# A change to a kernel

A Trainium2 kernel in Tile. Each change is traced through the code before it is run; then its result is given, and at the end why.

## The inputs

From the reference program:

~~~python
kernel_name = 'mk_prb_d1_jaxref_r4_87b623'
~~~

The reference program's inputs, by name, type and shape:

~~~text
L0_attn_x: float32 [16, 512, 256]
L0_attn_Wq: float32 [256, 256]
L0_attn_bq: float32 [256]
L0_attn_Wk: float32 [256, 256]
L0_attn_bk: float32 [256]
L0_attn_Wv: float32 [256, 256]
L0_attn_bv: float32 [256]
L0_attn_Wo: float32 [256, 256]
L0_attn_bo: float32 [256]
L0_ffn_gate_w: float32 [8, 256]
L0_ffn_beta: float32 [8]
L0_ffn_gate_proj_w: float32 [8, 256, 512]
L0_ffn_up_proj_w: float32 [8, 256, 512]
L0_ffn_down_proj_w: float32 [8, 512, 256]
L0_ffn_shared_gate_w: float32 [1, 256, 512]
L0_ffn_shared_up_w: float32 [1, 256, 512]
L0_ffn_shared_down_w: float32 [1, 512, 256]
~~~

## The kernel

This version passes the check below.

~~~python
from contextlib import ExitStack
import concourse.bass as bass
import concourse.tile as tile
from concourse import mybir
from concourse.bass import ts
from concourse.masks import make_identity
from concourse._compat import with_exitstack
FP = mybir.dt.float32
I32 = mybir.dt.int32
AF = mybir.ActivationFunctionType
ALU = mybir.AluOpType
AX = mybir.AxisListType
B, S, D = 16, 512, 256
NH, DK = 16, 16
DA = DK + 1
E, M = 8, 512
P = 128
NT = S // P
TT = B * NT
KC = D // P
MC = M // P
NB = 2 * TT + E - 1
SCALE = 1.0 / DK**0.5
MASKED = -10000.0
FAR = -1.0e30
EVERY = 1.0e-9
EPS = 1.0e-5
LOW = -3.0e38
@with_exitstack
def block_kernel(ctx: ExitStack, tc: tile.TileContext, a: dict, out: bass.AP):
    nc = tc.nc
    PSUM = bass.MemoryType.PSUM
    const = ctx.enter_context(tc.tile_pool(name="const", bufs=1))
    xp = ctx.enter_context(tc.tile_pool(name="xp", bufs=2))
    one = ctx.enter_context(tc.tile_pool(name="one", bufs=1))
    two = ctx.enter_context(tc.tile_pool(name="two", bufs=2))
    three = ctx.enter_context(tc.tile_pool(name="three", bufs=3))
    dram = ctx.enter_context(tc.tile_pool(name="dram", bufs=1, space=bass.MemoryType.DRAM))
    ps_a = ctx.enter_context(tc.tile_pool(name="ps_a", bufs=5, space=PSUM))
    ps_b = ctx.enter_context(tc.tile_pool(name="ps_b", bufs=3, space=PSUM))
    def bank_a():
        return ps_a.tile([P, 512], FP, tag="a", name="a")
    def bank_b():
        return ps_b.tile([P, 512], FP, tag="b", name="b")
    xn_d = dram.tile([TT * P, D], FP, tag="xn_d", name="xn_d")
    xT_d = dram.tile([B, P, KC, S], FP, tag="xT_d", name="xT_d")
    acc_d = dram.tile([TT * P, D], FP, tag="acc_d", name="acc_d")
    y_d = dram.tile([NB * P, D], FP, tag="y_d", name="y_d")
    by_tile = lambda d, b: d[b * S : (b + 1) * S].rearrange("(t p) d -> p t d", p=P)
    def load_x(b):
        x_sb = xp.tile([P, NT, D], FP, tag="x", name="x_sb")
        nc.sync.dma_start(out=x_sb, in_=a["x"][b].rearrange("(t p) d -> p t d", p=P))
        return x_sb
    def load(name, shape, src):
        t = const.tile(shape, FP, tag=name, name=name)
        nc.sync.dma_start(out=t, in_=src)
        return t
    x_first = load_x(0)
    gw = load("gw", [P, KC, E], a["wv"][:, NH * DA :].rearrange("(c p) n -> p c n", p=P))
    beta = load("beta", [P, E], a["beta"].partition_broadcast(P))
    ident = const.tile([P, P], FP, tag="ident", name="ident")
    make_identity(nc, ident)
    ones = const.tile([P, P], FP, tag="ones", name="ones")
    nc.gpsimd.memset(ones, 1.0)
    masked = const.tile([P, 1], FP, tag="masked", name="masked")
    nc.gpsimd.memset(masked, MASKED)
    window = const.tile([P, 2, P], FP, tag="window", name="window")
    nc.gpsimd.memset(window, 0.0)
    nc.gpsimd.affine_select(
        out=window[:, 0], in_=window[:, 0], compare_op=ALU.is_ge, fill=FAR,
        base=0, pattern=[[1, P]], channel_multiplier=-1,
    )
    nc.gpsimd.affine_select(
        out=window[:, 1], in_=window[:, 1], compare_op=ALU.is_ge, fill=FAR,
        base=0, pattern=[[-1, P]], channel_multiplier=1,
    )
    out_prev = const.tile([P, P], FP, tag="out_prev", name="out_prev")
    nc.gpsimd.memset(out_prev, 1.0)
    nc.gpsimd.affine_select(
        out=out_prev, in_=out_prev, compare_op=ALU.is_gt, fill=0.0,
        base=0, pattern=[[1, P]], channel_multiplier=-1,
    )
    out_own = const.tile([P, P], FP, tag="out_own", name="out_own")
    nc.gpsimd.memset(out_own, 1.0)
    nc.gpsimd.affine_select(
        out=out_own, in_=out_own, compare_op=ALU.is_gt, fill=0.0,
        base=0, pattern=[[-1, P]], channel_multiplier=1,
    )
    def count(name, pattern, n, by=0, base=0):
        t = const.tile([P, n], FP, tag=name, name=name)
        nc.gpsimd.iota(
            t, pattern=pattern, base=base, channel_multiplier=by,
            allow_small_or_imprecise_dtypes=True,
        )
        return t
    lane = count("lane", [[1, P]], P)
    block_no = count("block_no", [[1, NB]], NB)
    token_no = count("token_no", [[P, TT]], TT, by=1)
    last_first = count("last_first", [[-1, E]], E, base=E)
    logits = const.tile([P, TT, E], FP, tag="logits", name="logits")
    def norm(b, x_sb):
        st = two.tile([P, NT, 6], FP, tag="st", name="st")
        mv = two.tile([P, NT, 2], FP, tag="mv", name="mv")
        for t in range(NT):
            nc.vector.bn_stats(st[:, t], x_sb[:, t])
        for t in range(NT):
            nc.vector.bn_aggr(mv[:, t], st[:, t])
        var = two.tile([P, NT], FP, tag="var", name="var")
        nc.vector.tensor_scalar_add(var, mv[:, :, 1], EPS)
        root = two.tile([P, NT], FP, tag="root", name="root")
        nc.scalar.activation(root, var, AF.Sqrt)
        rstd = two.tile([P, NT], FP, tag="rstd", name="rstd")
        nc.vector.reciprocal(rstd, root)
        yy = two.tile([P, NT], FP, tag="yy", name="yy")
        nc.vector.tensor_mul(yy, rstd, rstd)
        nc.vector.tensor_mul(yy, yy, var)
        nc.vector.tensor_scalar(yy, yy, -0.5, 1.5, ALU.mult, ALU.add)
        nc.vector.tensor_mul(rstd, rstd, yy)
        xn = two.tile([P, NT, D], FP, tag="h", name="xn")
        for t in range(NT):
            nc.vector.tensor_scalar(
                xn[:, t], x_sb[:, t], mv[:, t, 0:1], rstd[:, t : t + 1],
                ALU.subtract, ALU.mult,
            )
        nc.sync.dma_start(out=by_tile(xn_d, b), in_=xn)
        xT = one.tile([P, KC, S], FP, tag=("qT", "ctxT")[b % 2], name="xT")
        for c in range(KC):
            tp = bank_a()
            for t in range(NT):
                nc.tensor.transpose(tp[:, ts(t, P)], xn[:, t, ts(c, P)], ident)
            nc.scalar.copy(xT[:, c], tp)
        nc.sync.dma_start(out=xT_d[b], in_=xT)
        pl = bank_b()
        for t in range(NT):
            for c in range(KC):
                nc.tensor.matmul(
                    pl[:, ts(t, E)], lhsT=xT[:, c, ts(t, P)], rhs=gw[:, c],
                    start=c == 0, stop=c == KC - 1,
                )
        nc.vector.tensor_copy(
            logits[:, ts(b, NT)], pl[:, : NT * E].rearrange("p (t e) -> p t e", t=NT)
        )
    x_next = x_first
    for b in range(B):
        x_sb, x_next = x_next, load_x(b + 1) if b + 1 < B else None
        norm(b, x_sb)
    wq = load("wq", [P, KC, D], a["wq"].rearrange("(c p) n -> p c n", p=P))
    wk = load("wk", [P, KC, 4, P], a["wk"].rearrange("(c p) g n -> p c g n", p=P))
    wv = load("wv", [P, KC, NH * DA], a["wv"][:, : NH * DA].rearrange("(c p) n -> p c n", p=P))
    bq = load("bq", [P, 2], a["bq"])
    bk = load("bk", [P, 4], a["bk"])
    bv = load("bv", [P, NH * DA], a["bv"].partition_broadcast(P))
    bo = load("bo", [P, D], a["bo"].partition_broadcast(P))
    wo = load("wo", [P, KC, D], a["wo"].rearrange("(c p) n -> p c n", p=P))
    wg = const.tile([P, E + 1, KC, M], FP, tag="wg", name="wg")
    wu = const.tile([P, E + 1, KC, M], FP, tag="wu", name="wu")
    wd = const.tile([P, E + 1, MC, D], FP, tag="wd", name="wd")
    for e in [E, *range(E)]:
        g, u, d = (
            (a["sg"][0], a["su"][0], a["sd"][0])
            if e == E
            else (a["gp"][e], a["up"][e], a["dp"][e])
        )
        nc.sync.dma_start(out=wg[:, e], in_=g.rearrange("(c p) m -> p c m", p=P))
        nc.sync.dma_start(out=wu[:, e], in_=u.rearrange("(c p) m -> p c m", p=P))
        nc.sync.dma_start(out=wd[:, e], in_=d.rearrange("(c p) n -> p c n", p=P))
    slots = const.tile([P, TT, 2], I32, tag="slots", name="slots")
    prob = const.tile([P, 2, TT], FP, tag="prob", name="prob")
    expert = const.tile([P, NB], I32, tag="expert", name="expert")
    source = const.tile([P, NB], I32, tag="source", name="source")
    def wide(t):
        return t.unsqueeze(2).to_broadcast([P, TT, E])
    def every(t):
        return t.unsqueeze(1).to_broadcast([P, TT, E])
    def route():
        pair = lambda tag: two.tile([P, 2, TT, E], FP, tag=tag, name="r_pair")
        flat_of = lambda tag, n: two.tile([P, n], FP, tag=tag, name="r_flat")
        area, hots = pair("h"), pair("h")
        score, work = area[:, 0], area[:, 1]
        nc.vector.tensor_tensor(score, logits, every(beta), ALU.add)
        pick = []
        chosen = one.tile([P, 2, TT], FP, tag="r_chosen", name="r_chosen")
        best = one.tile([P, TT], FP, tag="r_best", name="r_best")
        for k in range(2):
            nc.vector.tensor_reduce(best, score, AX.X, ALU.max)
            nc.vector.tensor_tensor(work, score, wide(best), ALU.is_equal)
            nc.vector.tensor_tensor(work, work, every(last_first), ALU.mult)
            nc.vector.tensor_reduce(best, work, AX.X, ALU.max)
            hot = hots[:, k]
            nc.vector.tensor_tensor(hot, every(last_first), wide(best), ALU.is_equal)
            nc.vector.tensor_tensor(work, hot, logits, ALU.mult)
            nc.vector.tensor_reduce(chosen[:, k], work, AX.X, ALU.add)
            if k == 0:
                nc.vector.scalar_tensor_tensor(score, hot, LOW, score, ALU.mult, ALU.add)
            pick.append(hot)
            yield
        nc.scalar.activation(prob, chosen, AF.Exp, scale=-1.0)
        nc.vector.tensor_scalar_add(prob, prob, 1.0)
        nc.vector.reciprocal(prob, prob)
        flat = flat_of("hr", TT * E)
        both = flat.rearrange("p (t e) -> p t e", e=E)
        nc.vector.tensor_tensor(both, pick[0], pick[1], ALU.add)
        before, total = bank_a(), bank_a()
        nc.tensor.matmul(before, lhsT=out_prev, rhs=flat, start=True, stop=True)
        nc.tensor.matmul(total, lhsT=ones, rhs=flat, start=True, stop=True)
        yield
        per = flat_of("hr", E * TT)
        nc.vector.tensor_copy(
            per.rearrange("p (e t) -> p t e", e=E), total.rearrange("p (t e) -> p t e", e=E)
        )
        upto = flat_of("tc", E * TT)
        nc.vector.tensor_tensor_scan(
            upto, ones[:, 0:1].to_broadcast([P, E * TT]), per, 0.0, ALU.mult, ALU.add
        )
        by_expert = upto.rearrange("p (e t) -> p e t", e=E)
        ends = one.tile([P, 2, E], FP, tag="r_ends", name="r_ends")
        nc.vector.tensor_copy(ends[:, 0], by_expert[:, :, TT - 1])
        each = one.tile([P, E], FP, tag="r_each", name="r_each")
        nc.vector.tensor_copy(each, ends[:, 0])
        nc.vector.tensor_tensor(each[:, 1:], ends[:, 0, 1:], ends[:, 0, : E - 1], ALU.subtract)
        whole = one.tile([P, E], I32, tag="r_whole", name="r_whole")
        nc.vector.tensor_scalar_add(each, each, float(P - 1))
        nc.vector.tensor_copy(whole, each)
        nc.vector.tensor_scalar(
            whole, whole, 7, 7, ALU.logical_shift_right, ALU.logical_shift_left
        )
        nc.vector.tensor_copy(each, whole)
        nc.vector.tensor_tensor_scan(
            ends[:, 1], ones[:, 0:1].to_broadcast([P, E]), each, 0.0, ALU.mult, ALU.add
        )
        yield
        nc.vector.tensor_tensor(upto, upto, per, ALU.subtract)
        base = by_expert
        nc.vector.tensor_tensor(each[:, 1:], ends[:, 1, : E - 1], ends[:, 0, : E - 1], ALU.subtract)
        nc.vector.tensor_tensor(
            base[:, 1:], base[:, 1:],
            each[:, 1:].unsqueeze(2).to_broadcast([P, E - 1, TT]), ALU.add,
        )
        place = flat_of("hr", TT * E).rearrange("p (t e) -> p t e", e=E)
        nc.vector.tensor_tensor(
            place, before.rearrange("p (t e) -> p t e", e=E),
            base.rearrange("p e t -> p t e"), ALU.add,
        )
        slot = one.tile([P, 2, TT], FP, tag="r_slot", name="r_slot")
        for k in range(2):
            nc.vector.tensor_tensor(work, pick[k], place, ALU.mult)
            nc.vector.tensor_reduce(slot[:, k], work, AX.X, ALU.add)
        yield
        nc.vector.tensor_copy(slots, slot.rearrange("p k t -> p t k"))
        part = one.tile([P, 2, TT, 2], I32, tag="r_part", name="r_part")
        nc.vector.tensor_single_scalar(part[:, 0], slots, 7, op=ALU.logical_shift_right)
        nc.vector.tensor_single_scalar(part[:, 1], slots, P - 1, op=ALU.bitwise_and)
        where = one.tile([P, 2, TT, 2], FP, tag="r_where", name="r_where")
        nc.vector.tensor_copy(where, part)
        done = two.tile([P, NB, E], FP, tag="h", name="r_done")
        first = one.tile([P, NB], FP, tag="r_first", name="r_first")
        nc.vector.tensor_scalar_mul(first, block_no, float(P))
        nc.vector.tensor_tensor(
            done, ends[:, 1].unsqueeze(1).to_broadcast([P, NB, E]),
            first.unsqueeze(2).to_broadcast([P, NB, E]), ALU.is_le,
        )
        nc.vector.tensor_reduce(first, done, AX.X, ALU.add)
        nc.vector.tensor_scalar_min(first, first, float(E - 1))
        nc.vector.tensor_copy(expert, first)
        yield
        found = bank_b()
        for t in range(TT):
            for k in range(2):
                hot_l = three.tile([P, P], FP, tag="xg", name="hot_l")
                nc.vector.tensor_scalar(
                    hot_l, lane, where[:, 1, t, k : k + 1], None, ALU.is_equal
                )
                hot_b = three.tile([P, NB], FP, tag="y", name="hot_b")
                nc.vector.tensor_scalar(
                    hot_b, block_no, where[:, 0, t, k : k + 1], token_no[:, t : t + 1],
                    ALU.is_equal, ALU.mult,
                )
                nc.tensor.matmul(
                    found[:, :NB], lhsT=hot_l, rhs=hot_b,
                    start=t == 0 and k == 0, stop=t == TT - 1 and k == 1,
                )
            if t % 2:
                yield
        nc.vector.tensor_copy(source, found[:, :NB])
    def project(b, into):
        xT = one.tile([P, KC, S], FP, tag="xT", name="xT")
        nc.sync.dma_start(out=xT, in_=xT_d[b])
        qT = one.tile([P, 2, S], FP, tag="qT", name="qT")
        kT = one.tile([P, 2, 2, S], FP, tag="kT", name="kT")
        for i in range(6):
            pp = bank_a()
            for c in range(KC):
                w = wq[:, c, ts(i, P)] if i < 2 else wk[:, c, i - 2]
                nc.tensor.matmul(pp, lhsT=w, rhs=xT[:, c], start=c == 0, stop=c == KC - 1)
            if i < 2:
                nc.vector.tensor_scalar_add(qT[:, i], pp, bq[:, i : i + 1])
            else:
                j = i - 2
                nc.scalar.activation(
                    kT[:, j // 2, j % 2], pp, AF.Identity, bias=bk[:, j : j + 1]
                )
            yield
        v = one.tile([P, NT, NH * DA], FP, tag="v", name="v")
        for t in range(NT):
            pv = bank_b()
            n = NH * DA
            for c in range(KC):
                nc.tensor.matmul(
                    pv[:, :n], lhsT=xT[:, c, ts(t, P)], rhs=wv[:, c],
                    start=c == 0, stop=c == KC - 1,
                )
            nc.vector.tensor_tensor(v[:, t], pv[:, :n], bv, ALU.add)
        yield
        pall = bank_b()
        for t in range(NT):
            nc.tensor.matmul(
                pall[:, : NH * DA], lhsT=ones, rhs=v[:, t], start=t == 0, stop=t == NT - 1
            )
        vall = one.tile([P, NH, DA], FP, tag="vall", name="vall")
        nc.scalar.mul(vall.rearrange("p h d -> p (h d)"), pall[:, : NH * DA], EVERY)
        into.update(xT=xT, qT=qT, kT=kT, v=v, vall=vall)
        yield
    def attention(w):
        qT, kT, v, vall = w["qT"], w["kT"], w["v"], w["vall"]
        ctxT = one.tile([P, KC, S], FP, tag="ctxT", name="ctxT")
        av, nmax, probs, probsT = {}, {}, {}, {}
        def scores(t, i):
            c, rows = i // 4, slice(32 * (i % 4), 32 * (i % 4) + 32)
            n0 = 0 if t else 1
            nk = (2 - n0) * P
            keys = slice((t - 1 + n0) * P, (t + 1) * P)
            if i == 0:
                nmax[t] = two.tile([P, NH], FP, tag="nmax", name="nmax")
            ps = bank_a().rearrange("p (s k) -> p s k", s=2)[:, :, :nk]
            nc.tensor.matmul(
                ps, lhsT=qT[rows, c, ts(t, P)], rhs=kT[rows, c, :, keys],
                start=True, stop=True,
            )
            pr = three.tile([P, 2, 2 * P], FP, tag="probs", name="probs")
            mask = window[:, n0:].rearrange("p a k -> p (a k)")
            for s in range(2):
                h = 2 * i + s
                nc.vector.tensor_tensor_reduce(
                    out=pr[:, s, :nk], in0=ps[:, s], in1=mask, scale=-SCALE,
                    scalar=-MASKED, op0=ALU.add, op1=ALU.min,
                    accum_out=nmax[t][:, h : h + 1],
                )
                nc.scalar.activation(
                    pr[:, s, :nk], pr[:, s, :nk], AF.Exp,
                    bias=nmax[t][:, h : h + 1], scale=-1.0,
                )
            probs[t, i] = pr
        def turn(t, i):
            nb = 2 if t else 1
            pr = probs.pop((t, i))
            tp = bank_a()
            for s in range(2):
                for k in range(nb):
                    nc.tensor.transpose(
                        tp[:, ts(s * nb + k, P)], pr[:, s, ts(k, P)], ident
                    )
            pT = three.tile([P, 4, P], FP, tag="probsT", name="probsT")
            to, n = pT.rearrange("p a q -> p (a q)"), 2 * nb * P
            if i % 2:
                nc.vector.tensor_copy(to[:, :n], tp[:, :n])
            else:
                nc.scalar.copy(to[:, :n], tp[:, :n])
            probsT[t, i] = pT
        def values(t, i):
            nb = 2 if t else 1
            if i == 0:
                av[t] = bank_b()
            pT = probsT.pop((t, i))
            for s in range(2):
                h = 2 * i + s
                for k in range(nb):
                    nc.tensor.matmul(
                        av[t][:, ts(h, DA)], lhsT=pT[:, s * nb + k],
                        rhs=v[:, t - nb + 1 + k, ts(h, DA)],
                        start=k == 0, stop=k == nb - 1,
                    )
        def finish(t):
            po = bank_b()
            for k in range(NT):
                w = out_own if k == t else out_prev if k == t - 1 else ones
                nc.tensor.matmul(
                    po[:, : NH * DA], lhsT=w, rhs=v[:, k], start=k == 0, stop=k == NT - 1
                )
            far = two.tile([P, NH], FP, tag="far", name="far")
            nc.scalar.activation(far, nmax[t], AF.Exp, bias=masked)
            tot = two.tile([P, NH, DA], FP, tag="tc", name="tot")
            nc.vector.tensor_tensor(
                tot, po[:, : NH * DA].rearrange("p (h d) -> p h d", h=NH),
                far.unsqueeze(2).to_broadcast([P, NH, DA]), ALU.mult,
            )
            nc.vector.tensor_tensor(
                tot, av.pop(t)[:, : NH * DA].rearrange("p (h d) -> p h d", h=NH), tot, ALU.add
            )
            rden = two.tile([P, NH], FP, tag="rden", name="rden")
            nc.vector.reciprocal(rden, tot[:, :, DK])
            cx = two.tile([P, NH, DK], FP, tag="cx", name="cx")
            nc.vector.tensor_tensor(
                cx, tot[:, :, :DK], rden.unsqueeze(2).to_broadcast([P, NH, DK]), ALU.mult
            )
            nc.vector.tensor_tensor(cx, cx, vall[:, :, :DK], ALU.add)
            return cx
        def turn_ctx(t, cx):
            tp = bank_b()
            flat = cx.rearrange("p h d -> p (h d)")
            for c in range(KC):
                nc.tensor.transpose(tp[:, ts(c, P)], flat[:, ts(c, P)], ident)
            nc.vector.tensor_copy(
                ctxT[:, :, ts(t, P)], tp[:, : KC * P].rearrange("p (c q) -> p c q", c=KC)
            )
        units = [(t, i) for t in range(NT) for i in range(NH // 2)]
        later = {}
        for u in range(len(units) + 7):
            if u < len(units):
                scores(*units[u])
            if 0 <= u - 2 < len(units):
                turn(*units[u - 2])
            if 0 <= u - 3 < len(units):
                t, i = units[u - 3]
                values(t, i)
                if i == NH // 2 - 1:
                    later[u + 3] = (t, finish(t))
            if u in later:
                turn_ctx(*later.pop(u))
            yield
        assert not later
        w["ctxT"] = ctxT
    def gated(h, pg, pu):
        nc.scalar.activation(h, pg, AF.Tanh, scale=0.5)
        nc.vector.scalar_tensor_tensor(h, h, 1.0, pg, ALU.add, ALU.mult)
        nc.vector.scalar_tensor_tensor(h, h, 0.5, pu, ALU.mult, ALU.mult)
    def shared(b, w):
        xT, ctxT = w["xT"], w["ctxT"]
        acc = load_x(b)
        nc.gpsimd.tensor_tensor(
            acc, acc, bo.unsqueeze(1).to_broadcast([P, NT, D]), ALU.add
        )
        halves = [two.tile([P, MC // 2, S], FP, tag="h", name="h") for _ in range(2)]
        h = [halves[m // 2][:, m % 2] for m in range(MC)]
        for m in range(MC):
            pg, pu = bank_a(), bank_a()
            for wt, ps in ((wg, pg), (wu, pu)):
                for c in range(KC):
                    nc.tensor.matmul(
                        ps, lhsT=wt[:, E, c, ts(m, P)], rhs=xT[:, c],
                        start=c == 0, stop=c == KC - 1,
                    )
            gated(h[m], pg, pu)
            yield
        for t in range(NT):
            po = bank_b()
            parts = [(ctxT[:, c, ts(t, P)], wo[:, c]) for c in range(KC)]
            parts += [(h[m][:, ts(t, P)], wd[:, E, m]) for m in range(MC)]
            for n, (l, r) in enumerate(parts):
                nc.tensor.matmul(
                    po[:, :D], lhsT=l, rhs=r, start=n == 0, stop=n == len(parts) - 1
                )
            nc.vector.tensor_tensor(acc[:, t], po[:, :D], acc[:, t], ALU.add)
            yield
        nc.sync.dma_start(out=by_tile(acc_d, b), in_=acc)
    def experts():
        gathered, turned, made, made_T = {}, {}, {}, {}
        def gather(i):
            g = three.tile([P, D], FP, tag="xg", name="xg")
            nc.gpsimd.indirect_dma_start(
                out=g, out_offset=None, in_=xn_d,
                in_offset=bass.IndirectOffsetOnAxis(ap=source[:, i : i + 1], axis=0),
            )
            gathered[i] = g
        def turn(i):
            g = gathered.pop(i)
            tp = bank_b()
            for c in range(KC):
                nc.tensor.transpose(tp[:, ts(c, P)], g[:, ts(c, P)], ident)
            gT = two.tile([P, KC, P], FP, tag="xgT", name="xgT")
            nc.scalar.copy(gT.rearrange("p c q -> p (c q)"), tp[:, : KC * P])
            turned[i] = gT
        number = {}
        def hidden(i):
            e = nc.tensor.value_load(expert[0:1, i : i + 1], min_val=0, max_val=E - 1)
            number[i] = e
            gT = turned.pop(i)
            pg, pu = bank_a(), bank_a()
            for wt, ps in ((wg, pg), (wu, pu)):
                for c in range(KC):
                    nc.tensor.matmul(
                        ps, lhsT=gT[:, c],
                        rhs=wt[:, bass.ds(e, 1), c].rearrange("p o m -> p (o m)"),
                        start=c == 0, stop=c == KC - 1,
                    )
            h = two.tile([P, M], FP, tag="hr", name="hr")
            gated(h, pg, pu)
            made[i] = h
        def turn_hidden(i):
            h = made.pop(i)
            tp = bank_a()
            for m in range(MC):
                nc.tensor.transpose(tp[:, ts(m, P)], h[:, ts(m, P)], ident)
            hT = one.tile([P, M], FP, tag="hrT", name="hrT")
            if i % 2:
                nc.vector.tensor_copy(hT, tp)
            else:
                nc.scalar.copy(hT, tp)
            made_T[i] = hT
        def down(i):
            hT, e = made_T.pop(i), number.pop(i)
            po = bank_b()
            for m in range(MC):
                nc.tensor.matmul(
                    po[:, :D], lhsT=hT[:, ts(m, P)],
                    rhs=wd[:, bass.ds(e, 1), m].rearrange("p o n -> p (o n)"),
                    start=m == 0, stop=m == MC - 1,
                )
            y = three.tile([P, D], FP, tag="y", name="y")
            nc.scalar.copy(y, po[:, :D])
            nc.sync.dma_start(out=y_d[ts(i, P)], in_=y)
        for i in range(2):
            gather(i)
        turn(0)
        for i in range(NB + 2):
            if i + 2 < NB:
                gather(i + 2)
            if i < NB:
                hidden(i)
            if i + 1 < NB:
                turn(i + 1)
            if 0 <= i - 1 < NB:
                turn_hidden(i - 1)
            if 0 <= i - 2 < NB:
                down(i - 2)
            yield
    def combine(b):
        acc = xp.tile([P, NT, D], FP, tag="x", name="x_sb")
        nc.sync.dma_start(out=acc, in_=by_tile(acc_d, b))
        for t in range(NT):
            for k in range(2):
                y = three.tile([P, D], FP, tag="y", name="yg")
                n = b * NT + t
                nc.gpsimd.indirect_dma_start(
                    out=y, out_offset=None, in_=y_d,
                    in_offset=bass.IndirectOffsetOnAxis(ap=slots[:, n, k : k + 1], axis=0),
                )
                nc.vector.scalar_tensor_tensor(
                    acc[:, t], y, prob[:, k, n : n + 1], acc[:, t], ALU.mult, ALU.add
                )
            yield
        nc.sync.dma_start(out=out[b].rearrange("(t p) d -> p t d", p=P), in_=acc)
    def sequences():
        for b in range(B):
            w = {}
            yield from project(b, w)
            yield from attention(w)
            yield from shared(b, w)
            ended[0] = b + 1
    def beside():
        yield from route()
        yield from experts()
        pace[0] = 0.5
        for b in range(B):
            while ended[0] <= b:
                yield
            yield from combine(b)
    ended = [0]
    main, side = sequences(), beside()
    pace = [0.21]
    owed = 0.0
    for n, _ in enumerate(main):
        owed += 0.7 if n < 55 else pace[0]
        while owed >= 1:
            owed -= 1
            next(side, None)
    for _ in side:
        pass
def _laid_out(i):
    import numpy as np
    f = np.float32
    heads = lambda w: np.asarray(w).T.reshape(D, NH, DK)
    wk = np.zeros((D, 2, 2, 4, 2, DK), f)
    bk = np.zeros((2, 2, 4, 2, DK), f)
    k_w = heads(i["L0_attn_Wk"]).reshape(D, 2, 4, 2, DK)
    k_b = np.asarray(i["L0_attn_bk"]).reshape(2, 4, 2, DK)
    for s in range(2):
        wk[:, :, s, :, s] = k_w[:, :, :, s]
        bk[:, s, :, s] = k_b[:, :, s]
    wv = np.zeros((D, NH, DA), f)
    wv[:, :, :DK] = heads(i["L0_attn_Wv"])
    bv = np.ones((NH, DA), f)
    bv[:, :DK] = np.asarray(i["L0_attn_bv"]).reshape(NH, DK)
    return {
        "x": i["L0_attn_x"],
        "wq": np.asarray(i["L0_attn_Wq"]).T,
        "bq": np.asarray(i["L0_attn_bq"]).reshape(2, P).T,
        "wk": wk.reshape(D, 4, P),
        "bk": bk.reshape(4, P).T,
        "wv": np.concatenate(
            [wv.reshape(D, NH * DA), np.asarray(i["L0_ffn_gate_w"]).T], axis=1
        ),
        "bv": bv.reshape(NH * DA),
        "wo": np.asarray(i["L0_attn_Wo"]).T,
        "bo": i["L0_attn_bo"],
        "beta": i["L0_ffn_beta"],
        "gp": i["L0_ffn_gate_proj_w"],
        "up": i["L0_ffn_up_proj_w"],
        "dp": i["L0_ffn_down_proj_w"],
        "sg": i["L0_ffn_shared_gate_w"],
        "su": i["L0_ffn_shared_up_w"],
        "sd": i["L0_ffn_shared_down_w"],
    }
def kernel(**inputs):
    import numpy as np
    import concourse.bacc as bacc
    from concourse.bass_utils import run_bass_kernel_spmd
    nc = bacc.Bacc("TRN2", target_bir_lowering=False, num_devices=1)
    arrays, args = {}, {}
    for name, value in _laid_out(inputs).items():
        v = np.ascontiguousarray(value)
        arrays[f"in_{name}"] = v
        args[name] = nc.dram_tensor(
            f"in_{name}", v.shape, mybir.dt.from_np(v.dtype), kind="ExternalInput"
        ).ap()
    out = nc.dram_tensor("out_0", (B, S, D), FP, kind="ExternalOutput").ap()
    with tile.TileContext(nc) as tc:
        block_kernel(tc, args, out)
    r = run_bass_kernel_spmd(nc, [arrays], core_ids=[0])
    return r.results[0]["out_0"]
~~~

## The check

Each version is built for the chip and then run in the instruction-level simulator with its race detector on. The run must end, and the outputs must be finite and agree with the reference within bounds. A version can fail by a data race, a semaphore race, a deadlock, NaN or inf, wrong values, a read of memory that it has not written, or a refusal by the build. The simulator fills memory that was never written with NaN and refuses most reads of bytes that still belong to an earlier tile. Tile gives a tile its slot at its first write; tiles of one tag take their slots in the order in which the code first writes them, while other ready work may be reordered; a deadlock over slots is found when the kernel is built.

## Change 1, to the kernel above

~~~diff
--- before.py
+++ after.py
@@ -26,6 +26,7 @@
 EVERY = 1.0e-9
 EPS = 1.0e-5
 LOW = -3.0e38
+EARLY = 4
 @with_exitstack
 def block_kernel(ctx: ExitStack, tc: tile.TileContext, a: dict, out: bass.AP):
     nc = tc.nc
@@ -140,10 +141,14 @@
         nc.vector.tensor_copy(
             logits[:, ts(b, NT)], pl[:, : NT * E].rearrange("p (t e) -> p t e", t=NT)
         )
-    x_next = x_first
-    for b in range(B):
-        x_sb, x_next = x_next, load_x(b + 1) if b + 1 < B else None
-        norm(b, x_sb)
+    def norms():
+        x_next = x_first
+        for b in range(B):
+            x_sb, x_next = x_next, load_x(b + 1) if b + 1 < B else None
+            norm(b, x_sb)
+            if b == 0:
+                load_expert(E)
+            yield
     wq = load("wq", [P, KC, D], a["wq"].rearrange("(c p) n -> p c n", p=P))
     wk = load("wk", [P, KC, 4, P], a["wk"].rearrange("(c p) g n -> p c g n", p=P))
     wv = load("wv", [P, KC, NH * DA], a["wv"][:, : NH * DA].rearrange("(c p) n -> p c n", p=P))
@@ -155,7 +160,7 @@
     wg = const.tile([P, E + 1, KC, M], FP, tag="wg", name="wg")
     wu = const.tile([P, E + 1, KC, M], FP, tag="wu", name="wu")
     wd = const.tile([P, E + 1, MC, D], FP, tag="wd", name="wd")
-    for e in [E, *range(E)]:
+    def load_expert(e):
         g, u, d = (
             (a["sg"][0], a["su"][0], a["sd"][0])
             if e == E
@@ -283,8 +288,7 @@
                 yield
         nc.vector.tensor_copy(source, found[:, :NB])
     def project(b, into):
-        xT = one.tile([P, KC, S], FP, tag="xT", name="xT")
-        nc.sync.dma_start(out=xT, in_=xT_d[b])
+        xT = load_turned(b)
         qT = one.tile([P, 2, S], FP, tag="qT", name="qT")
         kT = one.tile([P, 2, 2, S], FP, tag="kT", name="kT")
         for i in range(6):
@@ -433,12 +437,7 @@
         nc.scalar.activation(h, pg, AF.Tanh, scale=0.5)
         nc.vector.scalar_tensor_tensor(h, h, 1.0, pg, ALU.add, ALU.mult)
         nc.vector.scalar_tensor_tensor(h, h, 0.5, pu, ALU.mult, ALU.mult)
-    def shared(b, w):
-        xT, ctxT = w["xT"], w["ctxT"]
-        acc = load_x(b)
-        nc.gpsimd.tensor_tensor(
-            acc, acc, bo.unsqueeze(1).to_broadcast([P, NT, D]), ALU.add
-        )
+    def gate_up(xT):
         halves = [two.tile([P, MC // 2, S], FP, tag="h", name="h") for _ in range(2)]
         h = [halves[m // 2][:, m % 2] for m in range(MC)]
         for m in range(MC):
@@ -451,19 +450,43 @@
                     )
             gated(h[m], pg, pu)
             yield
-        for t in range(NT):
-            po = bank_b()
-            parts = [(ctxT[:, c, ts(t, P)], wo[:, c]) for c in range(KC)]
-            parts += [(h[m][:, ts(t, P)], wd[:, E, m]) for m in range(MC)]
-            for n, (l, r) in enumerate(parts):
-                nc.tensor.matmul(
-                    po[:, :D], lhsT=l, rhs=r, start=n == 0, stop=n == len(parts) - 1
-                )
-            nc.vector.tensor_tensor(acc[:, t], po[:, :D], acc[:, t], ALU.add)
+        return h
+    def add_product(acc, t, parts):
+        po = bank_b()
+        for n, (l, r) in enumerate(parts):
+            nc.tensor.matmul(
+                po[:, :D], lhsT=l, rhs=r, start=n == 0, stop=n == len(parts) - 1
+            )
+        nc.vector.tensor_tensor(acc[:, t], po[:, :D], acc[:, t], ALU.add)
+    def load_turned(b):
+        xT = one.tile([P, KC, S], FP, tag="xT", name="xT")
+        nc.sync.dma_start(out=xT, in_=xT_d[b])
+        return xT
+    def load_sums(b):
+        acc = xp.tile([P, NT, D], FP, tag="x", name="x_sb")
+        nc.sync.dma_start(out=acc, in_=by_tile(acc_d, b))
+        return acc
+    def load_residual(b):
+        acc = load_x(b)
+        nc.gpsimd.tensor_tensor(
+            acc, acc, bo.unsqueeze(1).to_broadcast([P, NT, D]), ALU.add
+        )
+        return acc
+    def early(b):
+        xT, acc = load_turned(b), load_residual(b)
+        h = yield from gate_up(xT)
+        for t in range(NT):
+            add_product(acc, t, [(h[m][:, ts(t, P)], wd[:, E, m]) for m in range(MC)])
             yield
         nc.sync.dma_start(out=by_tile(acc_d, b), in_=acc)
+    def output(b, w):
+        ctxT = w["ctxT"]
+        acc = load_sums(b) if b < EARLY else load_residual(b)
+        for t in range(NT):
+            add_product(acc, t, [(ctxT[:, c, ts(t, P)], wo[:, c]) for c in range(KC)])
+        nc.sync.dma_start(out=by_tile(acc_d, b), in_=acc)
     def experts():
-        gathered, turned, made, made_T = {}, {}, {}, {}
+        gathered, turned, hidden, made, made_T = {}, {}, {}, {}, {}
         def gather(i):
             g = three.tile([P, D], FP, tag="xg", name="xg")
             nc.gpsimd.indirect_dma_start(
@@ -480,20 +503,21 @@
             nc.scalar.copy(gT.rearrange("p c q -> p (c q)"), tp[:, : KC * P])
             turned[i] = gT
         number = {}
-        def hidden(i):
-            e = nc.tensor.value_load(expert[0:1, i : i + 1], min_val=0, max_val=E - 1)
-            number[i] = e
-            gT = turned.pop(i)
-            pg, pu = bank_a(), bank_a()
-            for wt, ps in ((wg, pg), (wu, pu)):
-                for c in range(KC):
-                    nc.tensor.matmul(
-                        ps, lhsT=gT[:, c],
-                        rhs=wt[:, bass.ds(e, 1), c].rearrange("p o m -> p (o m)"),
-                        start=c == 0, stop=c == KC - 1,
-                    )
+        def half_hidden(i, wt, c):
+            if i not in number:
+                number[i] = nc.tensor.value_load(
+                    expert[0:1, i : i + 1], min_val=0, max_val=E - 1
+                )
+                hidden[i] = bank_a(), bank_a()
+            nc.tensor.matmul(
+                hidden[i][wt is wu], lhsT=turned[i][:, c],
+                rhs=wt[:, bass.ds(number[i], 1), c].rearrange("p o m -> p (o m)"),
+                start=c == 0, stop=c == KC - 1,
+            )
+        def gate(i):
+            turned.pop(i)
             h = two.tile([P, M], FP, tag="hr", name="hr")
-            gated(h, pg, pu)
+            gated(h, *hidden.pop(i))
             made[i] = h
         def turn_hidden(i):
             h = made.pop(i)
@@ -506,72 +530,113 @@
             else:
                 nc.scalar.copy(hT, tp)
             made_T[i] = hT
-        def down(i):
-            hT, e = made_T.pop(i), number.pop(i)
-            po = bank_b()
-            for m in range(MC):
+        def half_down(i, half):
+            if half == 0:
+                sums[i] = bank_b()
+            po, e = sums[i], number[i]
+            for m in range(half * MC // 2, (half + 1) * MC // 2):
                 nc.tensor.matmul(
-                    po[:, :D], lhsT=hT[:, ts(m, P)],
+                    po[:, :D], lhsT=made_T[i][:, ts(m, P)],
                     rhs=wd[:, bass.ds(e, 1), m].rearrange("p o n -> p (o n)"),
                     start=m == 0, stop=m == MC - 1,
                 )
-            y = three.tile([P, D], FP, tag="y", name="y")
-            nc.scalar.copy(y, po[:, :D])
-            nc.sync.dma_start(out=y_d[ts(i, P)], in_=y)
+            if half == 1:
+                y = three.tile([P, D], FP, tag="y", name="y")
+                nc.scalar.copy(y, sums.pop(i)[:, :D])
+                nc.sync.dma_start(out=y_d[ts(i, P)], in_=y)
+                del made_T[i], number[i]
+        sums = {}
         for i in range(2):
             gather(i)
         turn(0)
-        for i in range(NB + 2):
+        for i in range(NB + 1):
             if i + 2 < NB:
                 gather(i + 2)
             if i < NB:
-                hidden(i)
+                half_hidden(i, wg, 0)
+                yield
+            if i >= 1:
+                turn_hidden(i - 1)
+            if i < NB:
+                half_hidden(i, wg, 1)
+                yield
+                half_hidden(i, wu, 0)
+                yield
+                half_hidden(i, wu, 1)
+                gate(i)
+                yield
             if i + 1 < NB:
                 turn(i + 1)
-            if 0 <= i - 1 < NB:
-                turn_hidden(i - 1)
-            if 0 <= i - 2 < NB:
-                down(i - 2)
-            yield
-    def combine(b):
-        acc = xp.tile([P, NT, D], FP, tag="x", name="x_sb")
-        nc.sync.dma_start(out=acc, in_=by_tile(acc_d, b))
-        for t in range(NT):
+            if i >= 1:
+                half_down(i - 1, 0)
+                yield
+                half_down(i - 1, 1)
+                yield
+    def final(b):
+        acc = load_sums(b)
+        xT = load_turned(b) if b >= EARLY else None
+        n0 = b * NT
+        got = {}
+        def fetch(t):
             for k in range(2):
                 y = three.tile([P, D], FP, tag="y", name="yg")
-                n = b * NT + t
                 nc.gpsimd.indirect_dma_start(
                     out=y, out_offset=None, in_=y_d,
-                    in_offset=bass.IndirectOffsetOnAxis(ap=slots[:, n, k : k + 1], axis=0),
-                )
+                    in_offset=bass.IndirectOffsetOnAxis(ap=slots[:, n0 + t, k : k + 1], axis=0),
+                )
+                got[t, k] = y
+        def add(t):
+            for k in range(2):
                 nc.vector.scalar_tensor_tensor(
-                    acc[:, t], y, prob[:, k, n : n + 1], acc[:, t], ALU.mult, ALU.add
-                )
-            yield
+                    acc[:, t], got.pop((t, k)), prob[:, k, n0 + t : n0 + t + 1], acc[:, t],
+                    ALU.mult, ALU.add,
+                )
+        if b < EARLY:
+            for t in range(NT):
+                fetch(t)
+                yield
+                add(t)
+        else:
+            h = yield from gate_up(xT)
+            for t in range(NT):
+                fetch(t)
+                add_product(acc, t, [(h[m][:, ts(t, P)], wd[:, E, m]) for m in range(MC)])
+                yield
+                add(t)
         nc.sync.dma_start(out=out[b].rearrange("(t p) d -> p t d", p=P), in_=acc)
-    def sequences():
-        for b in range(B):
-            w = {}
-            yield from project(b, w)
-            yield from attention(w)
-            yield from shared(b, w)
-            ended[0] = b + 1
-    def beside():
-        yield from route()
-        yield from experts()
-        pace[0] = 0.5
-        for b in range(B):
-            while ended[0] <= b:
-                yield
-            yield from combine(b)
-    ended = [0]
-    main, side = sequences(), beside()
-    pace = [0.21]
+        yield
+    def chain(*steps):
+        for g in steps:
+            yield from g
+    side = chain(*[early(b) for b in range(EARLY)])
+    for n, _ in enumerate(norms()):
+        if n >= 2:
+            next(side, None)
+    for e in range(E):
+        load_expert(e)
+    for n, _ in enumerate(route()):
+        next(side, None)
+    for _ in side:
+        pass
+    side = experts()
+    pace = NB * 6 / (B * (NT * NH // 2 + 4))
     owed = 0.0
-    for n, _ in enumerate(main):
-        owed += 0.7 if n < 55 else pace[0]
-        while owed >= 1:
-            owed -= 1
+    for b in range(B):
+        w = {}
+        for _ in project(b, w):
+            pass
+        for _ in attention(w):
+            owed += pace
+            while owed >= 1:
+                owed -= 1
+                next(side, None)
+        output(b, w)
+    for _ in side:
+        pass
+    late = chain(*[final(b) for b in range(EARLY, B)])
+    side = chain(*[final(b) for b in range(EARLY)])
+    for n, _ in enumerate(late):
+        if n % 4 == 3:
             next(side, None)
     for _ in side:
         pass
~~~

### Trace

1. The diff, in its order.
- `EARLY = 4` is a new constant.
- The norm loop becomes the generator `norms()`. It yields after each `norm(b, x_sb)` and calls `load_expert(E)` after b = 0. Tags: "x" (pool xp, 2 slots), "h" (pool two, 2 slots), "qT"/"ctxT", PSUM tags "a" (5) and "b" (3).
- The weight loop becomes `load_expert(e)`, which writes `wg`, `wu`, `wd`.
- `project` takes `xT` from `load_turned`, tag "xT", 1 slot.
- `shared` is split into `gate_up` (two "h" tiles, banks "a"), `add_product` (bank "b"), `early` and `output`. `load_sums` and `load_residual` use tag "x".
- `experts` is cut into `half_hidden`, `gate` and `half_down`, with the dicts `hidden` and `sums`.
- `combine` becomes `final(b)`; for b >= 4 it also runs `gate_up`.
- The driver interleaves `norms()` with `early`, then `route()` with `early`, then attention with `experts`, then late finals with early finals.

2. Names and build legality. `load_expert`, `load_turned`, `add_product`, `load_residual` and `gate_up` are all defined before the driver calls anything that uses them. `wg`, `wu`, `wd` exist as tiles before `norms()` is first advanced, since a generator body runs only at `next`. `sums = {}` is set before the first `half_down`. The operands are the old shapes in the old engines, and no new tag or larger tile is added, so there is no growth of space. This closes.

3. The driver's first trips:
`for n, _ in enumerate(norms()):` / `if n >= 2: next(side, None)`.
`early(0)` is advanced once after each of norms 2 to 7, which is six times:
- n=2: `load_turned(0)`, `load_residual(0)`, gate_up m=0.
- n=3: m=1.
- n=4: m=2.
- n=5: m=3.
- n=6: `add_product` t=0.
- n=7: t=1.
The products t=2 and t=3 come only while `route()` is advanced.

4. Tag "x", 2 slots. The order of first writes is x0, x1, x2, x3, r0 (the residual of `early(0)`), x4, x5, x6, x7. `load_x(b + 1)` is written before `norm(b, x_sb)`. Could x4 block? r0 takes the slot of x2, which `norm(2)` is finished with. x4 must then wait for x3, whose readers are in `norm(3)`, later in the code. Those reads do not need x4, and other ready work may be reordered, so x3 can be released. r0 keeps one slot to the end of `early(0)` and the others rotate through the other slot. Taken alone, tag "x" does not close a cycle.

5. Tag "h", 2 slots. Before `route`, its writers are `xn = two.tile([P, NT, D], FP, tag="h", name="xn")` and `halves = [two.tile([P, MC // 2, S], FP, tag="h", name="h") for _ in range(2)]`. A slot is given at first write. `h[m]` is `halves[m // 2]`, so halves[0] (call it H0) is first written at m=0 and halves[1] (H1) at m=2. The order is therefore:
xn0, xn1, xn2, H0, xn3, xn4, H1, xn5, xn6, xn7, then `area` and `hots` of `route`.

6. Slots by hand. H0 takes a slot once one of the earlier xn tiles is released. xn3 takes the other, then xn4 follows when `norm(3)` has stored and transposed xn3. H1 takes the slot of xn4. Now both slots are held by H0 and H1. xn5 needs one of them released. When does that happen? Every product reads all four m: `[(h[m][:, ts(t, P)], wd[:, E, m]) for m in range(MC)]` for t = 0 to 3. So neither H0 nor H1 is free until the matmuls of t=3 have run, and H1 must first be completed by m=3.

7. Can that work run before xn5? By data it can: m=3 needs `xT` of sequence 0 and the shared weights, and the products need H0, H1 and r0. Nothing there reads xn5. The scheduler may move ready work ahead, so the question is whether something else ties it to `norm(5)`. PSUM slots decide.

8. PSUM tag "a". `norm(5)` writes `tp = bank_a()` twice, through `nc.tensor.transpose(tp[:, ts(t, P)], xn[:, t, ts(c, P)], ident)`. In the code these come before `pg, pu = bank_a(), bank_a()` of m=3, which is reached only by the `next(side, None)` after norm 5. Tiles of one tag are first written in the order of the code, so m=3's pg waits for the first write of both `tp` tiles of norm 5, and those transposes read xn5. Five free banks do not change that order.

9. PSUM tag "b" gives the same tie again. `norm(5)` and `norm(6)` write `pl = bank_b()` before `po = bank_b()` of `add_product` t=0, and pl7 comes before t=1. pl5 reads the transposed xn5. So t=0, too, stands behind xn5, and t=2 and t=3 stand behind pl7.

10. The cycle is therefore: xn5's write waits for a slot of "h" held by H0 and H1; H0 and H1 are released only after m=3 and t=0 to t=3; m=3's bank waits behind `tp` of norm 5; that `tp` waits for xn5. Could a third slot break it? `two = ctx.enter_context(tc.tile_pool(name="two", bufs=2))` gives two, and no other tag is used for the halves. Could H1 come after xn5 and so leave a slot? m=2 is advanced at n=4, before `norm(5)`, so H1 is first in the order. The order is set by Python and does not depend on timing.

11. A second look at step 4: the x rotation needs `norm(b)` to proceed for b = 5, so x5 is stuck as well, but as a consequence only.

12. Remaining places, briefly.
- In `route`, `area` and `hots` would hold both "h" slots. `early(1)` and later want the same tag while they are live, and `early(1)` can already be advanced inside the route loop, so a further wait of this kind may exist there. It comes after the first cycle and need not be settled.
- `half_hidden` does the `value_load` once per i, on the first call with `wg, 0`, before any use of `number[i]`. The two gate and up groups use different banks. `half_down` starts at m=0 and stops at m=3 in one bank. These close.
- `output` for b < 4 adds to sums that `early` stored through `by_tile(acc_d, b)`; for b >= 4 it starts from the residual, and `final` adds gate_up later. `acc_d` is written before each read in the code. This closes.

13. Weighing. No missing name, illegal operand or changed arithmetic is found ahead of the cycle. The slot cycle over "h" with the PSUM tags "a" and "b" is fixed by the order of the code on every schedule, and such a deadlock is found when the kernel is built, before any simulated value. The forecast is a deadlock at `xn` of norm 5.

Verdict before the run: it deadlocks (chance of passing: 4 in 100).

### Result

The version deadlocked.

~~~text
DeadlockException: Deadlock detected!
Tile xT_797 (needed by I-798, InstDMACopy from kernel.py::463) is waiting for a slot of tag 'xT' (without tag= or offset=, a tile's tag is its name) of pool 'one' (bufs=1); all of that tag's slots are held by xT_305.
Tile x_sb_445 (needed by I-446, InstDMACopy from kernel.py::53) is waiting for a slot of tag 'x' of pool 'xp' (bufs=2); all of that tag's slots are held by x_sb_307, x_sb_383.
Tile xn_468 (needed by I-469, InstTensorScalarPtr from kernel.py::122) is waiting for a slot of tag 'h' of pool 'two' (bufs=2); all of that tag's slots are held by h_310, h_311.
If the tiles on a line above must be live at the same time, raise bufs= for their tag or give some of them another tag.
  line 691, in kernel: with tile.TileContext(nc) as tc:
~~~

## Trying a fix

Step 10 found it: xn_468 is norm 5's `xn`, and h_310 and h_311 are H0 and H1. The x_sb_445 and xT_797 lines are consequences. The halves need memory outside "h"; "kT", idle during `gate_up`, has exactly their 8192 bytes per partition.

~~~diff
--- before.py
+++ after.py
@@ -439,6 +439,6 @@
         nc.vector.scalar_tensor_tensor(h, h, 0.5, pu, ALU.mult, ALU.mult)
     def gate_up(xT):
-        halves = [two.tile([P, MC // 2, S], FP, tag="h", name="h") for _ in range(2)]
-        h = [halves[m // 2][:, m % 2] for m in range(MC)]
+        h_all = one.tile([P, MC, S], FP, tag="kT", name="h_all")
+        h = [h_all[:, m] for m in range(MC)]
         for m in range(MC):
             pg, pu = bank_a(), bank_a()
~~~

Norms and `route` then share "h" only among themselves, and each early part drains before `project` writes `kT`. No slot grows. The remaining risk is order: x4 must wait for norm 3, and the finals can have four "y" tiles open over three slots. The reads that free those slots need no later tile, so both should resolve. A hidden race remains possible. Chance of passing: 86 in 100.

The patched version passed the check.

The run confirms that the cycle over "h" is gone and that the outputs agree; the patched version was not run on a chip. The patch cures the fault. It adds two waits: `project(0)` can write `kT` only after the last early products, and the first late halves wait for the last scores. The residual still takes one of the two "x" slots, so x loads rotate through the other.

## Why change 1 failed

The rule is that tiles of one tag are first written in the order of the code, which the check states. A tile in a full tag therefore hangs if its holders are freed only by work that stands, in another tag, behind a tile that needs it. In the kernel before the change every norm came before any half, so no `xn` ever waited for one.

On a chip. The build stops while the instructions are being ordered, so no program exists and nothing reaches a chip.

The trace in hindsight. Steps 5, 6 and 8 decided it: the halves fill "h", and m=3's bank stands behind norm 5's `tp`.

Step 3 is false in its count. `B, S, D = 16, 512, 256` gives sixteen norms, so `side` is advanced fourteen times, after norms 2 to 15. The products t=2 and t=3 come after norms 8 and 9, and `early(1)` starts after norm 10. The end of step 5's list is false for the same reason: after xn7 come xn8 to xn10, then the halves of `early(1)` among xn11 to xn15, and only then `area` and `hots`. The list in step 4 ends too soon in the same way: x8 to x15 follow x7, with the residual of `early(1)` between x11 and x12. The order up to xn5, and so the cycle, stands.

Step 11 is false where it says "x5 is stuck as well". By the ids x5 is x_sb_383, which holds a slot beside the residual x_sb_307; the waiting tile x_sb_445 is x6.

Step 12's open doubt sets `area` and `hots` against the halves of `early(1)` and later. Those of `early(1)` are first written among the norms, before `area`, so the doubt can concern only `early(2)` and later. The failing run does not settle it. In the patched version it cannot arise, since the halves no longer use "h".

To carry over. When a phase is interleaved with another that shares a slot tag, list the tag's first writes in code order and check whether the tiles that fill it are released only by work whose other tags stand behind the next waiting tile.
